# A change to a kernel

A Trainium2 kernel in Tile for eight cores. Each change is traced through the code before it is run; then its result is given, and at the end why.

## The inputs

From the reference program:

~~~python
kernel_name = 'mk_seq_preln_d1_jaxref_r4_102af7'
~~~

The reference program's inputs, by name, type and shape, before any split over the cores:

~~~text
L0_attn_x: bfloat16 [8, 512, 256]
L0_attn_qkv_w: bfloat16 [768, 256]
L0_attn_out_w: bfloat16 [256, 256]
L0_ffn_w1_w: bfloat16 [1024, 256]
L0_ffn_w1_s: bfloat16 [1024]
L0_ffn_w2_w: bfloat16 [1024, 256]
L0_ffn_w2_s: bfloat16 [1024]
L0_ffn_h1_w: bfloat16 [1024, 1024]
L0_ffn_h1_s: bfloat16 [1024]
L0_ffn_h2_w: bfloat16 [1024, 1024]
L0_ffn_h2_s: bfloat16 [1024]
L0_ffn_w3_w: bfloat16 [256, 1024]
L0_ffn_w3_s: bfloat16 [256]
~~~

## The kernel

This version passes the check below.

~~~python
import numpy as np
import concourse.bass as bass
import concourse.tile as tile
from concourse import mybir
from concourse.libnrt import PhysicalAddress, get_dma_mask_from_physical, logical_to_physical_core_id
BF = mybir.dt.bfloat16
F32 = mybir.dt.float32
I32 = mybir.dt.int32
E = mybir.EngineType
ACT = mybir.ActivationFunctionType
ALU = mybir.AluOpType
ALL = ("core_a", "core_b", "hbm")
def input_shard_spec():
    return {
        "L0_attn_x": (ALL, None, None),
        "L0_ffn_w1_w": (ALL, None),
        "L0_ffn_w1_s": (ALL,),
        "L0_ffn_w2_w": (ALL, None),
        "L0_ffn_w2_s": (ALL,),
        "L0_ffn_h1_w": (ALL, None),
        "L0_ffn_h1_s": (ALL,),
        "L0_ffn_h2_w": (ALL, None),
        "L0_ffn_h2_s": (ALL,),
        "L0_ffn_w3_w": (None, ALL),
    }
def _constants():
    import ml_dtypes
    ident = np.eye(128, dtype=np.float32)
    perm = np.zeros((128, 256), np.float32)
    for h in range(8):
        for d in range(16):
            perm[16 * h + d, 32 * h + d] = 1.0
        for i in range(8):
            perm[16 * h + 2 * i + 1, 32 * h + 16 + 2 * i] = -1.0
            perm[16 * h + 2 * i, 32 * h + 16 + 2 * i + 1] = 1.0
    p = np.arange(128)
    jm = ((p[:, None] // 32 == p[None, :] // 32) & (p[:, None] % 16 == p[None, :] % 16)).astype(np.float32)
    diag = (p[:, None] <= p[None, :]).astype(np.float32)
    prev = (p[:, None] >= p[None, :]).astype(np.float32)
    prev0 = np.maximum(prev, (p[:, None] < 4).astype(np.float32))
    inv = (1.0 / np.float32(10000.0) ** (np.arange(0, 16, 2, dtype=np.float32) / np.float32(16))).astype(np.float32)
    ang = (np.arange(512, dtype=np.float32)[None, :] * inv[p % 8][:, None]).astype(np.float32)
    trig = np.where((p % 32 < 16)[:, None], np.cos(ang), np.sin(ang)).astype(np.float32)
    t, h = np.arange(4), np.arange(16)
    km = (4 * t[None, :, None] + p[:, None, None] // 32 == h[None, None, :]).astype(np.float32)
    km = np.repeat(km[..., None], 4, 3).reshape(128, 256)
    vm = np.repeat((p[:, None] // 4 == h[None, :]).astype(np.float32)[..., None], 17, 2).reshape(128, 272)
    sel = (p[:, None] == (np.arange(64) % 4)[None, :]).astype(np.float32)
    first = np.concatenate([ident, perm], 1)
    ones = np.ones((128, 128), np.float32)
    second = np.concatenate([trig, jm, diag, prev0, diag, prev, diag, prev, diag, km, vm, sel, ones], 1)
    return first.astype(ml_dtypes.bfloat16), second.astype(ml_dtypes.bfloat16)
def kernel(tc, ins, outs):
    nc = tc.nc
    out = outs[0]
    x = ins["L0_attn_x"]
    c1, c2 = _constants()
    c1_d = nc.inline_tensor(c1, name="const_first")
    c2_d = nc.inline_tensor(c2, name="const_second")
    groups = [list(range(8))]
    from contextlib import ExitStack
    with ExitStack() as es:
        sb = es.enter_context(tc.sbuf_pool(name="sb", bufs=1))
        wk = es.enter_context(tc.sbuf_pool(name="wk", bufs=2))
        pS = es.enter_context(tc.psum_pool(name="pS", bufs=2))
        pO = es.enter_context(tc.psum_pool(name="pO", bufs=2))
        pG = es.enter_context(tc.psum_pool(name="pG", bufs=2))
        def big(name):
            return pS.tile([128, 2, 512], F32, name=name, tag="s")
        def one(name, shape=(128, 512), dt=F32):
            return pG.tile(list(shape), dt, name=name, tag="g")
        def acc(name, shape=(128, 512), dt=F32):
            return pO.tile(list(shape), dt, name=name, tag="o")
        k1 = sb.tile([128, 384], BF, name="k1")
        xt = sb.tile([128, 4, 256], BF, name="xt")
        wq = sb.tile([128, 6, 256], BF, name="wq")
        k2 = sb.tile([128, 640], BF, name="k2")
        k3 = sb.tile([128, c2.shape[1] - 640], BF, name="k3")
        w12 = sb.tile([128, 2, 256], BF, name="w12")
        h1n = sb.tile([128, 1024], BF, name="h1n")
        h2n = sb.tile([128, 1024], BF, name="h2n")
        w3n = sb.tile([128, 2, 128], BF, name="w3n")
        scl = sb.tile([128, 4], BF, name="scl")
        scl3 = sb.tile([128, 2], BF, name="scl3")
        wo = sb.tile([128, 2, 256], BF, name="wo")
        xr = x[0].rearrange("(t p) e -> p t e", p=128)
        wqr = ins["L0_attn_qkv_w"].rearrange("(t p) e -> p t e", p=128)
        nc.sync.dma_start(out=xt[:, 0:2, :], in_=xr[:, 0:2, :])
        nc.scalar.dma_start(out=k1[:], in_=c1_d[:, :])
        nc.sync.dma_start(out=wq[:, 2:4, :], in_=wqr[:, 2:4, :])
        nc.scalar.dma_start(out=wq[:, 0:2, :], in_=wqr[:, 0:2, :])
        nc.sync.dma_start(out=k2[:], in_=c2_d[:, 0:640])
        nc.sync.dma_start(out=xt[:, 2:4, :], in_=xr[:, 2:4, :])
        nc.sync.dma_start(out=wq[:, 4:6, :], in_=wqr[:, 4:6, :])
        for i, n in enumerate(["w1_s", "w2_s", "h1_s", "h2_s"]):
            nc.sync.dma_start(out=scl[:, i : i + 1], in_=ins["L0_ffn_" + n].rearrange("(p o) -> p o", o=1))
        nc.sync.dma_start(out=w12[:, 0, :], in_=ins["L0_ffn_w1_w"][:, :])
        nc.sync.dma_start(out=w12[:, 1, :], in_=ins["L0_ffn_w2_w"][:, :])
        nc.sync.dma_start(out=k3[:], in_=c2_d[:, 640:])
        nc.sync.dma_start(out=h1n[:], in_=ins["L0_ffn_h1_w"][:, :])
        nc.sync.dma_start(out=scl3[:], in_=ins["L0_ffn_w3_s"].rearrange("(t p) -> p t", p=128))
        nc.sync.dma_start(out=h2n[:], in_=ins["L0_ffn_h2_w"][:, :])
        nc.sync.dma_start(out=w3n[:], in_=ins["L0_ffn_w3_w"].rearrange("(t p) e -> p t e", p=128))
        nc.sync.dma_start(out=wo[:], in_=ins["L0_attn_out_w"].rearrange("(t p) e -> p t e", p=128))
        ident = k1[:, 0:128]
        perm = k1[:, 128:384]
        trig = k2[:, 0:512]
        jm = k2[:, 512:640]
        maskA = k3[:, 0:384]
        maskB = k3[:, 384:896]
        kmask = k3[:, 896:1152].rearrange("p (t h g) -> p t h g", t=4, h=16)
        vmask = k3[0:64, 1152:1424]
        sel = k3[:, 1424:1488]
        ones = k3[:, 1488:1616]
        halfc = sb.tile([128, 4], F32, name="halfc")
        nc.gpsimd.memset(halfc[:], -0.5)
        zeros = sb.tile([128, 512], BF, name="zeros")
        nc.vector.memset(zeros[:], 0.0)
        wqT = [sb.tile([128, 2, 512], BF, name=f"wqT{i}") for i in range(2)]
        wvT = sb.tile([128, 2, 256], BF, name="wvT")
        woT = sb.tile([128, 2, 256], BF, name="woT")
        xn = sb.tile([128, 4, 256], BF, name="xn")
        xnT = [sb.tile([128, 2, 256], BF, name=f"xnT{i}") for i in range(2)]
        qT = sb.tile([128, 4, 512], BF, name="qT")
        kR = sb.tile([128, 4, 512], BF, name="kR")
        kT = sb.tile([128, 4, 512], BF, name="kT")
        v1 = sb.tile([128, 4, 16, 17], BF, name="v1")
        kg = sb.tile([128, 4, 16, 4], BF, name="kg")
        vg = sb.tile([64, 272], BF, name="vg")
        pgs = sb.tile([64, 256], BF, name="pgs")
        on = sb.tile([128, 4, 256], BF, name="on")
        rc = sb.tile([128, 4, 16], F32, name="rc")
        x2 = sb.tile([128, 4, 256], F32, name="x2")
        xn2 = sb.tile([128, 4, 256], BF, name="xn2")
        xn2T = sb.tile([128, 2, 512], BF, name="xn2T")
        hA = sb.tile([128, 8, 512], BF, name="hA")
        hB = sb.tile([128, 8, 512], BF, name="hB")
        hC = sb.tile([128, 8, 512], BF, name="hC")
        ob = sb.tile([128, 4, 256], BF, name="ob")
        send1 = sb.tile([128, 4, 128], BF, name="send1")
        send2 = sb.tile([128, 8, 128], BF, name="send2")
        send3 = sb.tile([128, 10, 128], BF, name="send3")
        every1 = sb.tile([128, 8, 4, 128], BF, name="every1")
        every2 = sb.tile([128, 8, 8, 128], BF, name="every2")
        every3 = sb.tile([128, 8, 10, 128], BF, name="every3")
        sclf = sb.tile([128, 4], F32, name="sclf")
        sclf3 = sb.tile([128, 2], F32, name="sclf3")
        def stats_a(src, n, tag):
            st = wk.tile([128, n, 6], F32, name="st", tag="st" + tag)
            for i in range(n):
                nc.vector.bn_stats(out=st[:, i, :], in_=src(i))
            return st
        def stats_b(st, n, tag):
            mv = wk.tile([128, n, 2], F32, name="mv", tag="mv" + tag)
            rs = wk.tile([128, n], F32, name="rs", tag="rs" + tag)
            for i in range(n):
                nc.vector.bn_aggr(out=mv[:, i, :], in_=st[:, i, :])
            nc.vector.tensor_scalar(out=rs[:], in0=mv[:, :, 1], scalar1=1e-5, scalar2=None, op0=ALU.add)
            nc.gpsimd.tensor_tensor(out=rs[:], in0=rs[:], in1=halfc[:, 0:n], op=ALU.pow)
            return mv, rs
        def stats(src, n, tag):
            return stats_b(stats_a(src, n, tag), n, tag)
        def normalize(src, dst, mv, rs, n, eng=None):
            for i in range(n):
                (eng or nc.vector).tensor_scalar(
                    out=dst(i), in0=src(i), scalar1=mv[:, i, 0:1], scalar2=rs[:, i : i + 1],
                    op0=ALU.subtract, op1=ALU.mult,
                )
        def transposes(ps, blocks):
            for i, b in enumerate(blocks):
                nc.tensor.transpose(ps[:, i, :], b, ident)
        def qk_half(qk, ps, kt):
            for fb in range(2):
                nc.tensor.matmul(
                    ps[kt][:, fb * 256 : fb * 256 + 256], lhsT=wq[:, 2 * qk + fb, kt * 128 : kt * 128 + 128],
                    rhs=perm, start=True, stop=True,
                )
        def v_weights():
            ps = one("pwv", (128, 4, 128), BF)
            transposes(ps, [wq[:, 4 + fb, kt * 128 : kt * 128 + 128] for kt in range(2) for fb in range(2)])
            nc.vector.tensor_copy(out=wvT[:].rearrange("p k (f c) -> p (k f) c", c=128), in_=ps[:])
        def x_transpose(hf):
            t0 = 2 * hf
            ps = one("pxT", (128, 4, 128), BF)
            transposes(ps, [xn[:, t0 + t, k * 128 : k * 128 + 128] for k in range(2) for t in range(2)])
            nc.vector.tensor_copy(out=xnT[hf][:], in_=ps[:].rearrange("p (k t) c -> p k (t c)", k=2))
        def rope(hf, qk, tp, ps):
            tok = slice(256 * hf, 256 * hf + 256)
            dst = kR if qk else qT
            for j in range(2):
                for kt in range(2):
                    c = (2 * tp + j) * 128
                    nc.tensor.matmul(ps[:, j, :], lhsT=wqT[qk][:, kt, c : c + 128], rhs=xnT[hf][:, kt, :],
                                     start=kt == 0, stop=kt == 1)
            nc.vector.tensor_tensor(out=dst[:, 2 * tp : 2 * tp + 2, tok], in0=ps,
                                    in1=trig[:, tok].unsqueeze(1).to_broadcast([128, 2, 256]), op=ALU.mult)
        def pair_sum(hf, tp):
            tok = slice(256 * hf, 256 * hf + 256)
            ps = one("pk", (128, 2, 256))
            for j in range(2):
                nc.tensor.matmul(ps[:, j, :], lhsT=jm, rhs=kR[:, 2 * tp + j, tok], start=True, stop=True)
            nc.scalar.copy(out=kT[:, 2 * tp : 2 * tp + 2, tok], in_=ps[:])
        def values(hf):
            t0 = 2 * hf
            ps = one("pv", (128, 2, 256))
            for t in range(2):
                for kt in range(2):
                    nc.tensor.matmul(ps[:, t, :], lhsT=xnT[hf][:, kt, t * 128 : t * 128 + 128], rhs=wvT[:, kt, :],
                                     start=kt == 0, stop=kt == 1)
            nc.scalar.copy(out=v1[:, t0 : t0 + 2, :, 0:16], in_=ps[:].rearrange("p t (h d) -> p t h d", d=16))
        def shard_blocks(blocks, dst, eng):
            ps = one("pwt", (128, len(blocks), 128), BF)
            transposes(ps, blocks)
            if eng is nc.scalar:
                nc.scalar.copy(out=dst, in_=ps[:])
            else:
                eng.tensor_copy(out=dst, in_=ps[:])
        def scale(dst, s, eng):
            eng.tensor_scalar(out=dst, in0=dst, scalar1=s, scalar2=None, op0=ALU.mult)
        def warm(dst):
            nc.tensor.matmul(dst, lhsT=zeros[:, 0:128], rhs=zeros[:], start=True, stop=True)
        S, P, O = {}, {}, {}
        def scores(i):
            hf, pi = divmod(i, 8)
            hq, pr = divmod(pi, 2)
            ps = S[i] = big("sc")
            if i < 2 or 10 <= i < 14:
                warm(ps[:, 0, :])
            for a in range(2):
                r = 2 * pr + a
                kap = kT[32 * r : 32 * r + 32, hq, :]
                qap = qT[32 * r : 32 * r + 32, hq, :]
                s = ps[:, a, :]
                if hf == 0:
                    nc.tensor.matmul(s[:, 0:256], lhsT=kap[:, 0:128], rhs=qap[:, 0:256], start=True, stop=True)
                    nc.tensor.matmul(s[:, 256:384], lhsT=kap[:, 128:256], rhs=qap[:, 128:256], start=True, stop=True)
                else:
                    nc.tensor.matmul(s[:, 0:128], lhsT=kap[:, 128:256], rhs=qap[:, 256:384], start=True, stop=True)
                    nc.tensor.matmul(s[:, 128:384], lhsT=kap[:, 256:384], rhs=qap[:, 256:512], start=True, stop=True)
                    nc.tensor.matmul(s[:, 384:512], lhsT=kap[:, 384:512], rhs=qap[:, 384:512], start=True, stop=True)
        def exps(i):
            n = 384 if i < 8 else 512
            P[i] = wk.tile([128, 2, 512], BF, name="pT", tag="pT", bufs=6)
            nc.scalar.activation(out=P[i][:, :, 0:n], in_=S[i][:, :, 0:n], func=ACT.Exp)
        def mask(i, eng):
            n = 384 if i < 8 else 512
            m = maskA if i < 8 else maskB
            eng.tensor_tensor(out=P[i][:, :, 0:n], in0=P[i][:, :, 0:n],
                              in1=m.unsqueeze(1).to_broadcast([128, 2, n]), op=ALU.mult)
        def weighted(i):
            hf, pi = divmod(i, 8)
            if pi == 0:
                O[hf] = [acc(f"o{t}", (128, 16, 17)) for t in range(2)]
                if hf == 1:
                    for t in range(2):
                        nc.tensor.matmul(O[1][t][:].rearrange("p h d -> p (h d)"), lhsT=pgs[:, 128 * t : 128 * t + 128],
                                         rhs=vg[:], start=True, stop=False, skip_group_check=True)
            if hf == 0:
                uses = [(0, 0, 0, True, True), (1, 0, 1, True, False), (1, 1, 2, False, True)]
            else:
                uses = [(0, 1, 0, False, False), (0, 2, 1, False, True), (1, 2, 2, False, False), (1, 3, 3, False, True)]
            for a in range(2):
                h = 2 * pi + a
                for t, kc, blk, st, sp in uses:
                    nc.tensor.matmul(O[hf][t][:, h, :], lhsT=P[i][:, a, blk * 128 : blk * 128 + 128], rhs=v1[:, kc, h, :],
                                     start=st, stop=sp, skip_group_check=True)
        def globals_kv():
            nc.vector.tensor_tensor(out=kg[:], in0=kT[:, :, 0:4].unsqueeze(2).to_broadcast([128, 4, 16, 4]), in1=kmask, op=ALU.mult)
            ps = one("pvg", (64, 272))
            nc.tensor.matmul(ps[:], lhsT=sel, rhs=v1[:, 0, :, :].rearrange("p h d -> p (h d)"), start=True, stop=True)
            nc.vector.tensor_tensor(out=vg[:], in0=ps[:], in1=vmask, op=ALU.mult)
        def globals_p():
            ps = one("pg", (64, 256))
            for t in range(4):
                nc.tensor.matmul(ps[:], lhsT=kg[:, t, :, :].rearrange("p h g -> p (h g)"), rhs=qT[:, t, 256:512], start=t == 0, stop=t == 3)
            nc.scalar.activation(out=pgs[:], in_=ps[:], func=ACT.Exp)
        def divide(hf):
            for t in range(2):
                g = 2 * hf + t
                nc.vector.reciprocal(out=rc[:, g, :], in_=O[hf][t][:, :, 16])
                nc.vector.tensor_tensor(
                    out=on[:, g, :].rearrange("p (h d) -> p h d", d=16), in0=O[hf][t][:, :, 0:16],
                    in1=rc[:, g, :].unsqueeze(2).to_broadcast([128, 16, 16]), op=ALU.mult)
        oT = [sb.tile([128, 2, 2, 128], BF, name=f"oT{i}") for i in range(2)]
        LN2 = {}
        def post_a(hf):
            ps = one("poT", (128, 4, 128), BF)
            transposes(ps, [on[:, 2 * hf + t, k * 128 : k * 128 + 128] for t in range(2) for k in range(2)])
            nc.vector.tensor_copy(out=oT[hf][:].rearrange("p t k c -> p (t k) c"), in_=ps[:])
        def post_b(hf):
            t0 = 2 * hf
            ps = one("py", (128, 2, 256))
            for t in range(2):
                for k in range(2):
                    nc.tensor.matmul(ps[:, t, :], lhsT=oT[hf][:, t, k, :], rhs=woT[:, k, :], start=k == 0, stop=k == 1)
            nc.vector.tensor_tensor(out=x2[:, t0 : t0 + 2, :], in0=ps[:], in1=xt[:, t0 : t0 + 2, :], op=ALU.add)
        def post_s(hf):
            LN2[hf] = stats(lambda i: x2[:, 2 * hf + i, :], 2, "p")
        def post_c(hf):
            t0 = 2 * hf
            normalize(lambda i: x2[:, t0 + i, :], lambda i: xn2[:, t0 + i, :], *LN2[hf], 2)
        def post_d(hf):
            t0 = 2 * hf
            ps = one("px2", (128, 4, 128), BF)
            transposes(ps, [xn2[:, t0 + t, k * 128 : k * 128 + 128] for k in range(2) for t in range(2)])
            nc.scalar.copy(out=xn2T[:, :, 256 * hf : 256 * hf + 256], in_=ps[:].rearrange("p (k t) c -> p k (t c)", k=2))
        ZG = {}
        def gate_mm(hf, mp, alloc):
            tok = slice(256 * hf, 256 * hf + 256)
            z, g = ZG[hf, mp] = alloc()
            for dst, which in ((z, 0), (g, 1)):
                for j in range(2):
                    for kt in range(2):
                        nc.tensor.matmul(dst[:, j, :], lhsT=every1[:, 2 * mp + j, 2 * which + kt, :], rhs=xn2T[:, kt, tok],
                                         start=kt == 0, stop=kt == 1)
        UG = {}
        def gate_t(hf, mp, copy_g):
            z, g = ZG[hf, mp]
            th = wk.tile([128, 2, 256], BF, name="th", bufs=3)
            if copy_g:
                gs = wk.tile([128, 2, 256], BF, name="gs", bufs=4)
                nc.scalar.copy(out=gs[:], in_=g)
                g = gs[:]
            nc.scalar.activation(out=th[:], in_=z, func=ACT.Tanh, scale=0.5)
            UG[hf, mp] = z, g, th, copy_g
        def gate_u(hf, mp):
            z, g, th, copy_g = UG[hf, mp]
            u = wk.tile([128, 2, 256], BF if copy_g else F32, name="u", tag="ub" if copy_g else "u", bufs=3)
            nc.vector.scalar_tensor_tensor(out=u[:], in0=th[:], scalar=1.0, in1=z, op0=ALU.add, op1=ALU.mult)
            UG[hf, mp] = u, g
        def gate_h(hf, mp, eng):
            tok = slice(256 * hf, 256 * hf + 256)
            u, g = UG[hf, mp]
            eng.tensor_tensor(out=hA[:, 2 * mp : 2 * mp + 2, tok], in0=u[:], in1=g, op=ALU.mult)
        def gate(hf, mp):
            gate_t(hf, mp, False)
            gate_u(hf, mp)
            gate_h(hf, mp, nc.vector)
        def small_zg():
            return [one(n, (128, 2, 256))[:] for n in ("z", "gg")]
        def o_zg():
            return [acc(n, (128, 2, 256))[:] for n in ("zo", "go")]
        def big_zg():
            t = big("zg")
            return [t[:, i, :].rearrange("p (a b) -> p a b", a=2) for i in range(2)]
        def layer(ev, src, dst, tok, mps=range(4)):
            n = tok.stop - tok.start
            for mp in mps:
                ps = big("ph")
                for j in range(2):
                    for kt in range(8):
                        nc.tensor.matmul(ps[:, j, 0:n], lhsT=ev[:, 2 * mp + j, kt, :], rhs=src[:, kt, tok], start=kt == 0, stop=kt == 7)
                nc.scalar.activation(out=dst[:, 2 * mp : 2 * mp + 2, tok], in_=ps[:, :, 0:n], func=ACT.Gelu)
        def last_mm(t, ps, kts):
            for kt in kts:
                nc.tensor.matmul(ps[:], lhsT=hC[:, kt, 128 * t : 128 * t + 128],
                                 rhs=every3[:, kt, 8:10, :].rearrange("p a b -> p (a b)"), start=kt == 0, stop=kt == 7)
        def last_add(t, ps):
            nc.vector.tensor_tensor(out=ob[:, t, :], in0=ps[:], in1=x2[:, t, :], op=ALU.add)
        def h1_part(ps, mp, q):
            for j in range(2):
                for kt in (2 * q, 2 * q + 1):
                    nc.tensor.matmul(ps[:, mp % 2, 256 * j : 256 * j + 256], lhsT=every2[:, 2 * mp + j, kt, :], rhs=hA[:, kt, 0:256],
                                     start=kt == 0, stop=kt == 7, skip_group_check=True)
        def check_sums():
            le = wk.tile([128, 64], F32, name="le")
            ok = wk.tile([128, 64], BF, name="ok")
            r = rc[:].rearrange("p t h -> p (t h)")
            nc.vector.tensor_scalar(out=le[:], in0=r, scalar1=1e24, scalar2=None, op0=ALU.is_le)
            nc.vector.scalar_tensor_tensor(out=ok[:], in0=r, scalar=1e-24, in1=le[:], op0=ALU.is_ge, op1=ALU.mult)
            return ok
        def count_sums(ok):
            cnt = sb.tile([128, 1], I32, name="cnt")
            ps = one("pc", (128, 64))
            nc.tensor.matmul(ps[:], lhsT=ones, rhs=ok[:], start=True, stop=True)
            with nc.allow_low_precision("counts up to 8192"):
                nc.vector.tensor_reduce(out=cnt[:], in_=ps[:], op=ALU.add, axis=mybir.AxisListType.X)
            return cnt
        def gelu_table():
            one_ = wk.tile([128, 1], BF, name="gt")
            nc.scalar.activation(out=one_[:], in_=halfc[:, 0:1], func=ACT.Gelu)
        def redo():
            bias = wk.tile([128, 4, 512], BF, name="bias", bufs=1)
            pick = wk.tile([128, 4], BF, name="pick", bufs=1)
            nc.gpsimd.memset(bias[:], 0.0)
            for t in range(4):
                nc.gpsimd.affine_select(out=bias[:, t, :], in_=bias[:, t, :], compare_op=ALU.is_ge, fill=-1e30,
                                        base=128 * t, channel_multiplier=1, pattern=[[-1, 512]])
                if t:
                    nc.gpsimd.affine_select(out=bias[:, t, 4:512], in_=bias[:, t, 4:512], compare_op=ALU.is_ge, fill=-1e30,
                                            base=4 - 128 * t + 128, channel_multiplier=-1, pattern=[[1, 508]])
            nc.vector.memset(pick[:], 0.0)
            for r in range(4):
                nc.vector.memset(pick[32 * r : 32 * r + 32, r : r + 1], 1.0)
            kS = wk.tile([128, 512], BF, name="kS", bufs=1)
            qS = wk.tile([128, 512], BF, name="qS", bufs=1)
            vS = wk.tile([128, 4, 17], BF, name="vS", bufs=1)
            pr = wk.tile([128, 1], F32, name="pr", bufs=1)
            qt = wk.tile([128, 128], BF, name="qt", bufs=1)
            sm = wk.tile([128, 512], F32, name="sm", bufs=1)
            mx = wk.tile([128, 1], F32, name="mx", bufs=1)
            pb = wk.tile([128, 512], BF, name="pb", bufs=1)
            pq = wk.tile([128, 4, 128], BF, name="pq", bufs=1)
            iv = wk.tile([128, 1], F32, name="iv", bufs=1)
            with tc.For_i(0, 4, 1) as i:
                nc.vector.tensor_copy(out=kS[:].unsqueeze(1), in_=kT[:, bass.ds(i, 1), :])
                with tc.For_i(0, 4, 1) as r:
                    nc.vector.tensor_copy(out=pr[:], in_=pick[:, bass.ds(r, 1)])
                    nc.vector.tensor_scalar(out=qS[:].unsqueeze(1), in0=qT[:, bass.ds(i, 1), :], scalar1=pr[:], scalar2=None, op0=ALU.mult)
                    nc.vector.tensor_copy(out=vS[:], in_=v1[:].rearrange("p t h d -> p t (h d)")[:, :, bass.ds(i * 68 + r * 17, 17)])
                    with tc.For_i(0, 4, 1) as t:
                        nc.vector.tensor_copy(out=qt[:], in_=qS[:, bass.ds(t * 128, 128)])
                        sp = acc("sq")
                        nc.tensor.matmul(sp[:], lhsT=qt[:], rhs=kS[:], start=True, stop=True)
                        nc.vector.tensor_tensor(out=sm[:].unsqueeze(1), in0=sp[:].unsqueeze(1), in1=bias[:, bass.ds(t, 1), :], op=ALU.add)
                        nc.vector.tensor_reduce(out=mx[:], in_=sm[:], op=ALU.max, axis=mybir.AxisListType.X, negate=True)
                        nc.scalar.activation(out=pb[:], in_=sm[:], func=ACT.Exp, bias=mx[:], scale=1.0)
                        tp = one("pbT", (128, 4, 128), BF)
                        transposes(tp, [pb[:, 128 * c : 128 * c + 128] for c in range(4)])
                        nc.vector.tensor_copy(out=pq[:], in_=tp[:])
                        op = acc("op", (128, 17))
                        for c in range(4):
                            nc.tensor.matmul(op[:], lhsT=pq[:, c, :], rhs=vS[:, c, :], start=c == 0, stop=c == 3)
                        nc.vector.reciprocal(out=iv[:], in_=op[:, 16:17])
                        nc.vector.tensor_scalar(out=on[:].rearrange("p t e -> p (t e)")[:, bass.ds(t * 256 + i * 64 + r * 16, 16)],
                                                in0=op[:, 0:16], scalar1=iv[:], scalar2=None, op0=ALU.mult)
            tm = wk.tile([128, 256], BF, name="tm", bufs=1)
            tT = wk.tile([128, 2, 128], BF, name="tT", bufs=1)
            xf = wk.tile([128, 256], F32, name="xf", bufs=1)
            with tc.For_i(0, 4, 1) as t:
                nc.vector.tensor_copy(out=tm[:].unsqueeze(1), in_=on[:, bass.ds(t, 1), :])
                ps = one("poT", (128, 2, 128), BF)
                transposes(ps, [tm[:, 128 * k : 128 * k + 128] for k in range(2)])
                nc.vector.tensor_copy(out=tT[:], in_=ps[:])
                py = acc("py", (128, 256))
                for k in range(2):
                    nc.tensor.matmul(py[:], lhsT=tT[:, k, :], rhs=woT[:, k, :], start=k == 0, stop=k == 1)
                nc.vector.tensor_tensor(out=xf[:].unsqueeze(1), in0=py[:].unsqueeze(1), in1=xt[:, bass.ds(t, 1), :], op=ALU.add)
                nc.vector.tensor_copy(out=x2[:, bass.ds(t, 1), :], in_=xf[:].unsqueeze(1))
                mv, rs = stats(lambda i: xf[:], 1, "r")
                normalize(lambda i: xf[:], lambda i: tm[:], mv, rs, 1)
                ps = one("px2", (128, 2, 128), BF)
                transposes(ps, [tm[:, 128 * k : 128 * k + 128] for k in range(2)])
                nc.vector.tensor_copy(out=xn2T[:, :, bass.ds(t * 128, 128)], in_=ps[:])
            w1S = wk.tile([128, 4, 128], BF, name="w1S", bufs=1)
            th = wk.tile([128, 256], F32, name="thr", bufs=1)
            with tc.For_i(0, 8, 1) as m:
                nc.vector.tensor_copy(out=w1S[:].unsqueeze(1), in_=every1[:, bass.ds(m, 1), :, :])
                zg = one("zg", (128, 2, 256))
                for k in range(4):
                    nc.tensor.matmul(zg[:, k // 2, :], lhsT=w1S[:, k, :], rhs=xn2T[:, k % 2, 0:256], start=k % 2 == 0, stop=k % 2 == 1)
                nc.scalar.activation(out=th[:], in_=zg[:, 0, :], func=ACT.Tanh, scale=0.5)
                nc.vector.scalar_tensor_tensor(out=th[:], in0=th[:], scalar=1.0, in1=zg[:, 0, :], op0=ALU.add, op1=ALU.mult)
                nc.vector.tensor_tensor(out=hA[:, bass.ds(m, 1), 0:256], in0=th[:].unsqueeze(1), in1=zg[:, 1, :].unsqueeze(1), op=ALU.mult)
            w2S = wk.tile([128, 8, 128], BF, name="w2S", bufs=1)
            with tc.For_i(0, 8, 1) as m:
                nc.vector.tensor_copy(out=w2S[:].unsqueeze(1), in_=every2[:, bass.ds(m, 1), :, :])
                ph = acc("ph", (128, 256))
                for k in range(8):
                    nc.tensor.matmul(ph[:], lhsT=w2S[:, k, :], rhs=hA[:, k, 0:256], start=k == 0, stop=k == 7)
                nc.scalar.activation(out=hB[:, bass.ds(m, 1), 0:256], in_=ph[:].unsqueeze(1), func=ACT.Gelu)
            gelu_table()
        H1 = []
        lo, hi = slice(0, 256), slice(256, 512)
        order = es.enter_context(tc.manual_schedule(engines={E.PE, E.Activation, E.DVE, E.Pool}))
        weights = tc.collective(replica_groups=groups, shared_outs=[every1[:], every2[:], every3[:]], sems=3)
        cc = weights.__enter__()
        wps = one("warm")
        for i in range(7):
            warm(wps[:])
        ln = stats(lambda i: xt[:, i, :], 2, "a")
        both = big("pw")
        pk = [both[:, 0, :], both[:, 1, :]]
        for kt in range(2):
            qk_half(1, pk, kt)
        for kt in range(2):
            nc.scalar.copy(out=wqT[1][:, kt, :], in_=pk[kt])
        normalize(lambda i: xt[:, i, :], lambda i: xn[:, i, :], *ln, 2)
        pq_ = [acc(f"pw{kt}")[:] for kt in range(2)]
        qk_half(0, pq_, 0)
        nc.scalar.activation(out=wqT[0][:, 0, :], in_=pq_[0], func=ACT.Copy, scale=0.25)
        x_transpose(0)
        qk_half(0, pq_, 1)
        nc.scalar.activation(out=wqT[0][:, 1, :], in_=pq_[1], func=ACT.Copy, scale=0.25)
        nc.gpsimd.memset(v1[:, :, :, 16:17], 1.0)
        st_b = stats_a(lambda i: xt[:, 2 + i, :], 2, "b")
        for qk in (1, 0):
            rope(0, qk, 0, big("pkq")[:, 0, :].rearrange("p (j c) -> p j c", j=2))
        rope(0, 1, 1, acc("pk1", (128, 2, 256))[:])
        pair_sum(0, 0)
        v_weights()
        rope(0, 0, 1, acc("pq1", (128, 2, 256))[:])
        scores(0)
        exps(0)
        pair_sum(0, 1)
        ln_b = stats_b(st_b, 2, "b")
        scores(1)
        exps(1)
        values(0)
        def prep_scales():
            nc.vector.tensor_copy(out=sclf[:], in_=scl[:])
            nc.vector.tensor_scalar(out=sclf[:, 1:2], in0=sclf[:, 1:2], scalar1=0.5, scalar2=None, op0=ALU.mult)
            nc.vector.tensor_copy(out=sclf3[:], in_=scl3[:])
        def scale_12():
            for i in range(2):
                scale(w12[:, i, :], sclf[:, i : i + 1], nc.gpsimd)
        def send_12():
            shard_blocks([w12[:, i, k * 128 : k * 128 + 128] for i in range(2) for k in range(2)], send1[:], nc.scalar)
        def scale_h1():
            scale(h1n[:], sclf[:, 2:3], nc.gpsimd)
        def scale_rest():
            scale(h2n[:], sclf[:, 3:4], nc.gpsimd)
            for i in range(2):
                scale(w3n[:, i, :], sclf3[:, i : i + 1], nc.gpsimd)
        def gate_all(hf, mp, alloc):
            gate_mm(hf, mp, alloc)
            gate(hf, mp)
        def send(i, e, src):
            inc = cc.remote_dma_broadcast_einops(
                e[:].rearrange("p r a b -> p r (a b)"), src[:].rearrange("p a b -> p (a b)"),
                remote_sem=cc.sems[i], repeat="R p f -> S p R f")
            cc.wait_inc(cc.sems[i], inc, acquire=[e[:]])
        def half_rope(qk, tp):
            return lambda: rope(1, qk, tp, one("pr", (128, 2, 256))[:])
        def shard_h(src, dst, eng):
            return lambda: shard_blocks([src[:, k * 128 : k * 128 + 128] for k in range(8)], dst, eng)
        def shard_w3():
            shard_blocks([w3n[:, i, :] for i in range(2)], send3[:, 8:10, :], nc.scalar)
        def out_weights():
            shard_blocks([wo[:, fb, kt * 128 : kt * 128 + 128] for kt in range(2) for fb in range(2)],
                         woT[:].rearrange("p k (f c) -> p (k f) c", c=128), nc.scalar)
        def norm_b():
            normalize(lambda i: xt[:, 2 + i, :], lambda i: xn[:, 2 + i, :], *ln_b, 2)
        fill = {
            0: [norm_b, prep_scales, scale_12, scale_h1],
            1: [lambda: x_transpose(1)],
            2: [half_rope(1, 0), send_12, lambda: send(0, every1, send1), scale_rest],
            3: [half_rope(0, 0), lambda: pair_sum(1, 0)],
            4: [half_rope(1, 1)],
            5: [half_rope(0, 1), lambda: pair_sum(1, 1)],
            6: [lambda: values(1), globals_kv],
            7: [globals_p],
            8: [out_weights, shard_h(h1n, send2[:], nc.scalar), lambda: send(1, every2, send2)],
            9: [lambda: post_a(0)],
            10: [lambda: post_s(0), shard_w3],
            11: [lambda: post_c(0)],
            12: [shard_h(h2n, send3[:, 0:8, :], nc.vector), lambda: send(2, every3, send3)],
            13: [lambda: post_d(0), lambda: exps(15)],
            14: [lambda: gate_mm(0, 0, small_zg), lambda: gate_t(0, 0, True)],
            15: [lambda: gate_mm(0, 1, big_zg), lambda: gate_t(0, 1, True), lambda: gate_u(0, 0), lambda: gate_h(0, 0, nc.vector)],
        }
        late = {9}
        aside = (9, 11)
        for i in range(16):
            if i + 2 < 16:
                scores(i + 2)
            if i in late:
                for f in fill[i]:
                    f()
            if i >= 1:
                weighted(i - 1)
            if i == 9:
                post_b(0)
            if i < 11 and i not in aside:
                mask(i, nc.vector)
            if 11 <= i < 14:
                mask(i + 1, nc.vector)
            if i == 15:
                mask(15, nc.vector)
            if i + 1 in aside:
                mask(i + 1, nc.gpsimd)
            if i + 2 < 15:
                exps(i + 2)
            if i == 8:
                divide(0)
            if i not in late:
                for f in fill.get(i, []):
                    f()
        weights.__exit__(None, None, None)
        weighted(15)
        gate_mm(0, 2, small_zg)
        gate_t(0, 2, True)
        divide(1)
        H1.append(big("h1"))
        h1_part(H1[0], 0, 0)
        h1_part(H1[0], 1, 0)
        gate_u(0, 1)
        gate_h(0, 1, nc.vector)
        gate_mm(0, 3, o_zg)
        gate_t(0, 3, True)
        gelu_table()
        gate_u(0, 2)
        gate_h(0, 2, nc.vector)
        ok = check_sums()
        post_a(1)
        gate_u(0, 3)
        gate_h(0, 3, nc.vector)
        H1.append(big("h1"))
        h1_part(H1[1], 2, 0)
        h1_part(H1[1], 3, 0)
        for mp in range(2):
            h1_part(H1[mp // 2], mp, 1)
        cnt = count_sums(ok)
        post_b(1)
        post_s(1)
        for mp in range(2, 4):
            h1_part(H1[mp // 2], mp, 1)
        for mp in range(4):
            h1_part(H1[mp // 2], mp, 2)
        post_c(1)
        for i in range(2):
            for j in range(2):
                h1_part(H1[i], 2 * i + j, 3)
            if i == 0:
                post_d(1)
            nc.scalar.activation(out=hB[:, 4 * i : 4 * i + 4, lo], in_=H1[i][:].rearrange("p m (a b) -> p (m a) b", a=2), func=ACT.Gelu)
        safe = nc.values_load(cnt[0:1, 0:1], min_val=0, max_val=8192)
        with tc.If(safe != 8192):
            redo()
        gate_all(1, 0, small_zg)
        gate_all(1, 1, o_zg)
        layer(every3, hB, hC, lo, [0])
        gate_all(1, 2, small_zg)
        layer(every3, hB, hC, lo, [1])
        gate_all(1, 3, o_zg)
        layer(every3, hB, hC, lo, [2, 3])
        allo = [sb.tile([128, n, 8, 256], BF, name=f"allo{i}") for i, n in enumerate((2, 1, 1))]
        for a in allo:
            nc.gpsimd.memset(a[:], 0.0)
        gather = tc.collective(replica_groups=groups, shared_outs=[a[:] for a in allo], sems=3)
        gc = gather.__enter__()
        def collect(parts):
            for arm in tc.SwitchCoreId([E.Pool], n=128):
                rank = arm.logical % 8
                to = logical_to_physical_core_id(arm.logical - rank, arm.node_id_4)
                pa = PhysicalAddress.from_phys(to, node_id=arm.node_id_4)
                mask_ = get_dma_mask_from_physical(int(arm) % 128, to)
                if rank:
                    for slot, tiles in parts:
                        for i, t in enumerate(tiles):
                            gc.remote_dma(allo[slot][:, i, rank, :], ob[:, t, :], remote_sem=gc.sems[slot],
                                          pid=pa.pnc, routing_id=pa.rid, dma_engine_mask=mask_)
                else:
                    n = 0
                    for r in range(1, 8):
                        src = logical_to_physical_core_id(arm.logical + r, arm.node_id_4)
                        n += bin(get_dma_mask_from_physical(src, to)).count("1")
                    gc.wait_entry_barrier(synchronizes=[allo[slot][:] for slot, _ in parts])
                    for slot, tiles in parts:
                        gc.wait_inc(gc.sems[slot], n * len(tiles), acquire=[allo[slot][:]])
            for slot, tiles in parts:
                for i, t in enumerate(tiles):
                    rows = out[:, 128 * t : 128 * t + 128, :].rearrange("r p e -> p r e")
                    eng = nc.scalar if t == 3 else nc.sync
                    eng.dma_start(out=rows[:, 0, :], in_=ob[:, t, :])
                    nc.sync.dma_start(out=rows[:, 1:5, :], in_=allo[slot][:, i, 1:5, :])
                    eng.dma_start(out=rows[:, 5:8, :], in_=allo[slot][:, i, 5:8, :])
        layer(every2, hA, hB, hi)
        for t in range(2):
            ps = one("pl", (128, 256))
            last_mm(t, ps, range(8))
            last_add(t, ps)
        collect([(0, [0, 1])])
        for t in (2, 3):
            tok = slice(128 * t, 128 * t + 128)
            ps = one("pl", (128, 256))
            layer(every3, hB, hC, tok)
            last_mm(t, ps, range(8))
            last_add(t, ps)
            collect([(t - 1, [t])])
        gather.__exit__(None, None, None)
~~~

## The check

Each version is built for the chip and then run in the instruction-level simulator with its race detector on. The run must end, and the outputs must be finite and agree with the reference within bounds. A version can fail by a data race, a semaphore race, a deadlock, NaN or inf, wrong values, a read of memory that it has not written, or a refusal by the build. The simulator fills memory that was never written with NaN and refuses most reads of bytes that still belong to an earlier tile. Tile gives a tile its slot at its first write; tiles of one tag take their slots in the order in which the code first writes them, while other ready work may be reordered; a deadlock over slots is found when the kernel is built.

## Change 1, to the kernel above

~~~diff
--- before.py
+++ after.py
@@ -540,7 +540,7 @@
             5: [half_rope(0, 1), lambda: pair_sum(1, 1)],
             6: [lambda: values(1), globals_kv],
             7: [globals_p],
-            8: [out_weights, shard_h(h1n, send2[:], nc.scalar), lambda: send(1, every2, send2)],
+            8: [out_weights, shard_h(h1n, send2[:], nc.gpsimd), lambda: send(1, every2, send2)],
             9: [lambda: post_a(0)],
             10: [lambda: post_s(0), shard_w3],
             11: [lambda: post_c(0)],
~~~

### Trace

1. The diff has one hunk. In `fill[8]`, the third argument of `shard_h(h1n, send2[:], ...)` goes from `nc.scalar` to `nc.gpsimd`. It touches the copy inside `shard_blocks`: source is the PSUM tile `pwt` of tag "g" in pool `pG`, destination is `send2`, SBUF [128, 8, 128] bf16. No semaphore, tag, shape or index is altered.

2. What runs at i = 8. `shard_h` returns `lambda: shard_blocks([src[:, k * 128 : k * 128 + 128] for k in range(8)], dst, eng)`. Index 8 is not in `late = {9}`, so the loop `for f in fill.get(i, [])` calls it once, at build time, unconditionally. The blocks are h1n[:, 0:128], then h1n[:, 384:512] in the middle, and h1n[:, 896:1024] last; eight of them.

3. Inside `shard_blocks`: `ps = one("pwt", (128, len(blocks), 128), BF)`. `one` is `pG.tile(list(shape), dt, name=name, tag="g")`, and `pG` is `es.enter_context(tc.psum_pool(name="pG", bufs=2))`. So `ps` is PSUM, [128, 8, 128] bf16: 8 × 128 × 2 = 2048 bytes per partition, exactly one bank. `transposes(ps, blocks)` writes it with TensorE, which is legal: the eight outputs start at byte offsets 0, 256, ..., 1792.

4. Which branch is taken. The code reads `if eng is nc.scalar: nc.scalar.copy(out=dst, in_=ps[:])`, else `eng.tensor_copy(out=dst, in_=ps[:])`. With `eng` equal to `nc.gpsimd`, the second runs: `nc.gpsimd.tensor_copy(out=send2[:], in_=ps[:])`. The method exists for that engine, and shapes agree at [128, 8, 128] on both sides, both bf16.

5. Question: may GpSimd read that source? The input is `ps[:]`, in PSUM. The Trainium skill's PSUM page states that GpSimd can neither read nor write PSUM, with zero ports of either kind, and that any GpSimd op with a PSUM operand fails the BIR verifier of the compiler back end. The operand is a static tile, and the engine is named explicitly, so nothing can move this copy elsewhere: engine choice applies to `nc.any` only. The operand is illegal.

6. Question: do other uses of gpsimd in the same kernel touch PSUM and thus show such an access accepted? `nc.gpsimd.memset(halfc[:], -0.5)` is SBUF. `nc.gpsimd.tensor_tensor(out=rs[:], ... op=ALU.pow)` has SBUF tiles from `wk`. `scale(h1n[:], sclf[:, 2:3], nc.gpsimd)` works on `sb` tiles. `mask(i + 1, nc.gpsimd)` multiplies `P[i]`, a `wk` tile, by `k3` columns. `gate_h` has an `eng` argument but is passed `nc.vector` everywhere. Every existing Pool compute operand lies in SBUF; the new copy is the only Pool instruction with a PSUM one.

7. Question: would ordering fail apart from that? `h1n` is scaled by Pool in `scale_h1` at i = 0, before the transposes at i = 8. The copy's output `send2` is read by `send(1, every2, send2)`, which follows in the same list, and Tile tracks that read after write. On Pool's queue, the copy comes after `mask(9, nc.gpsimd)` issued at i = 8, since `i + 1 in aside` holds for 9. The mask has its inputs from `exps(9)`, issued at i = 7, so that predecessor does not wait on the copy.

8. Slots: tag "g" has two buffers. The next user, `poT` in `post_a(0)` at i = 9, comes one tile later, and `py` in `post_b(0)` may take the slot of `pwt` freed by the Pool copy. The copy needs only the transposes and Pool's earlier work, neither of which needs `py`. No cycle appears here, so slot order adds no fault.

9. Weighing: ordering, slots and shapes hold. The one fault is certain on every schedule and is met before execution: a Pool `tensor_copy` with a PSUM input, which the checks for the chip do not allow. The forecast is a refusal by the build on the operand of `nc.gpsimd.tensor_copy(out=send2[:], in_=ps[:])`.

Verdict before the run: the build refuses it (chance of passing: 2 in 100).

### Result

The version was refused by the build.

~~~text
ValueError: I-514 (InstTensorCopy): ins[0], tensor 'pwt_505', is in PSUM, which the Pool engine (nc.gpsimd) cannot read or write, and the compiler refuses it. Issue this instruction on nc.vector or nc.scalar, or give it a tensor in SBUF
~~~

## Trying a fix

Step 5 found this fault: ins[0] of InstTensorCopy I-514, 'pwt_505', is the PSUM tile `pwt` that `nc.gpsimd` in `fill[8]` makes Pool read. The repair needs an engine with PSUM access, and to keep the copy off ScalarE that is `nc.vector`; Pool would need a staging copy as well.

~~~diff
--- before.py
+++ after.py
@@ -541,5 +541,5 @@
             6: [lambda: values(1), globals_kv],
             7: [globals_p],
-            8: [out_weights, shard_h(h1n, send2[:], nc.gpsimd), lambda: send(1, every2, send2)],
+            8: [out_weights, shard_h(h1n, send2[:], nc.vector), lambda: send(1, every2, send2)],
             9: [lambda: post_a(0)],
             10: [lambda: post_s(0), shard_w3],
~~~

VectorE may read PSUM, and `shard_h(h2n, send3[:, 0:8, :], nc.vector)` already makes the same copy of eight blocks. Shapes, slots and the send stay as they were. The new risk is the copy's place on VectorE, behind `mask(8, nc.vector)` and `divide(0)`; both depend only on work traced earlier, so no cycle arises, and Tile orders `send2` before its send. No second fault is in sight. Chance of passing: 96 in 100.

The patched version passed the check.

The run confirms that the copy from PSUM to `send2` is accepted on VectorE, and that order, slots and values hold there in the simulator; the patched version was not run on a chip. The patch cures the fault and keeps the copy off ScalarE, but gives up Pool as its engine. Keeping Pool would take a staging tile in SBUF, filled by VectorE or ScalarE, inside `shard_blocks`; no run tested that.

## Why change 1 failed

The rule is that Pool has no path to PSUM, for reading or for writing. It comes from the build's message and from the Trainium skill's PSUM page, and no wait or order can lift it. Before the change, `nc.scalar` protected these lines: it takes the `nc.scalar.copy` branch, and ScalarE may read PSUM, as VectorE may. The output is in SBUF, so no PSUM write rule applies.

On a chip. The build refuses this version, so no program exists and nothing reaches a chip.

The trace in hindsight. The forecast was right. Step 5 decided it, resting on steps 3 and 4, which hold: the tile comes from the PSUM pool, and the else branch issues the copy on the engine it is given. The recount of step 3 gives one full bank, with the last block at offset 1792. The survey in step 6 also holds over the memsets, masks, scales, the `pow` and the `affine_select` calls.

The result settles the operand's legality. The ordering and slot findings of steps 7 and 8 were not run for the Pool version; the patched version passed with the copy on VectorE, which does not test Pool's queue.

To carry over. When a change moves an instruction to `nc.gpsimd` through an engine argument, follow the argument into the helper and check which pool each operand comes from; an operand in a PSUM pool, source or destination, is illegal for that engine.
